# A change to a kernel

A Trainium2 kernel in raw Bass. Each change is traced through the code before it is run; then its result is given, and at the end why.

## The inputs

From the reference program:

~~~python
kernel_name = 'mk_cond_seq_d4_seqx_r4_53c734'
~~~

The reference program's inputs, by name, type and shape:

~~~text
x: float32 [32, 64, 512]
itok_B_17_1546: int32 [32]
itok_B_1_2: int32 [32]
_lenS: int32 [32]
L0_cond_Wq: float32 [512, 512]
L0_cond_Wk: float32 [512, 512]
L0_cond_Wv: float32 [512, 512]
L0_cond_Wp: float32 [512, 512]
L0_cond_bp: float32 [512]
L0_cond_cW1: float32 [512, 2048]
L0_cond_cb1: float32 [2048]
L0_cond_cW2: float32 [2048, 512]
L0_cond_cb2: float32 [512]
L0_cond_mW1: float32 [1024, 2048]
L0_cond_mb1: float32 [2048]
L0_cond_mW2: float32 [2048, 512]
L0_cond_mb2: float32 [512]
L1_cond_W_down: float32 [3, 512, 256]
L1_cond_b_down: float32 [3, 256]
L1_cond_W_up: float32 [3, 256, 512]
L1_cond_b_up: float32 [3, 512]
L1_cond_gamma: float32 [3, 512]
L1_cond_beta: float32 [3, 512]
L2_cond_Wq: float32 [512, 512]
L2_cond_Wk: float32 [512, 512]
L2_cond_Wv: float32 [512, 512]
L2_cond_Wp: float32 [512, 512]
L2_cond_bp: float32 [512]
L2_cond_cW1: float32 [512, 2048]
L2_cond_cb1: float32 [2048]
L2_cond_cW2: float32 [2048, 512]
L2_cond_cb2: float32 [512]
L2_cond_mW1: float32 [1024, 2048]
L2_cond_mb1: float32 [2048]
L2_cond_mW2: float32 [2048, 512]
L2_cond_mb2: float32 [512]
L3_cond_W_down: float32 [3, 512, 256]
L3_cond_b_down: float32 [3, 256]
L3_cond_W_up: float32 [3, 256, 512]
L3_cond_b_up: float32 [3, 512]
L3_cond_ln_w: float32 [3, 512]
L3_cond_ln_b: float32 [3, 512]
~~~

## The kernel

This version passes the check below. Parts that the changes do not touch are left out, as marked.

~~~python
from contextlib import ExitStack
import concourse.bass as bass
from concourse import mybir
F32 = mybir.dt.float32
F32R = mybir.dt.float32r
I32 = mybir.dt.int32
ALU = mybir.AluOpType
ACT = mybir.ActivationFunctionType
AX_X = mybir.AxisListType.X
P = 128
V = 512
KC = V // P
HID = 4 * V
BN = 256
ROLES = 3
BATCHES, SEQ = 32, 64
HALVES = 2
LAYERS = 2
PASSES = HALVES * LAYERS
T = BATCHES * SEQ // HALVES
NB = BATCHES // HALVES
TB = 512
NTB = T // TB
TILES = T // P
TPB = TB // P
GH = 256
MC = GH // P
NG = HID // GH
UNITS = 2 * NG
LOT = ROLES * KC * BN
RP = BN + 3 * V
SCALE = float(V) ** -0.5
EPS = 1e-5
CB1, MB1 = 0, HID // P
BP, CB2, MB2 = 2 * (HID // P), 2 * (HID // P) + KC, 2 * (HID // P) + 2 * KC
NBIAS = 2 * (HID // P) + 3 * KC
HI, LO = 0, 1
PRODUCTS = ((HI, HI), (HI, LO), (LO, HI))
P1, P2, P3, P4, P5, P6, P7 = range(7)
MADE = (P1, P5, P2, P6, P7, P4, P3)
PLACE = {i: n for n, i in enumerate(MADE)}
H00, H11, H10, H01 = range(4)
PLAIN = {(0, 0): P6, (0, 1): P7, (1, 0): P4, (1, 1): P3}
PLAIN_ORDER = (P6, P7, P4, P3)
QUADS = (H00, H10, H01, H11)
STRASSEN = UNITS - 2
BASE, KB = 16512, 1024
def cond_seq_kernel(nc, x_in, fuse_in, c1_in, c2_in, m1_in, m2_in, down_in, up_in, roles_in, bias_in, codes_in, role_in, out):
    with ExitStack() as ctx:
        def at(name, shape, dt, kb):
            return nc.alloc_sbuf_tensor_at(name, shape, dt, offset=BASE + int(kb * KB))
        def sem(name):
            return ctx.enter_context(nc.semaphore(name))
        fused = nc.dram_tensor("fused", (2 * LAYERS, P, 2 * KC * V), F32, kind="Internal").ap()
        xmid = nc.dram_tensor("xmid", (NTB, P, KC, TB), F32, kind="Internal").ap()
        XI, AC, AO, CO, HS, ZT, WT, CT = 0, 16, 32, 88, 144, 160, 168, 204
# ... lines 57 to 94 left out
        bias = at("bias", [P, LAYERS, NBIAS], F32, CT + 0.5)
# ... lines 96 to 103 left out
        stats = at("stats", [P, 2, 6], F32, CT + 2.375)
        mv = at("mv", [P, 2, 2], F32, CT + 2.4375)
# ... lines 106 to 108 left out
        psum = ctx.enter_context(nc.psum_tensor("psum", [P, 8, 512], F32))
# ... lines 110 to 123 left out
        def diagonal(h, c):
            return scores[batch_rows[h], :, c, h * SEQ:(h + 1) * SEQ]
        def a_halves(pair, f):
            return a_bank[pair][f][:, :].rearrange("p (i c q) -> p i c q", i=2, c=2)
        def a_part(b, pair, f):
            return acc[:, f, b * TB + pair * 256:b * TB + (pair + 1) * 256].rearrange("p (i q) -> p i q", i=2)
        def bank_a():
            return ps[0]
        def bank_b():
            return ps[1]
        def bank_c(u):
            return ps[6 + u % 2]
        d_out = ps[2:6]
        d_bank, u_bank, h_bank = [ps[6], ps[7]], [ps[0], ps[1], ps[5]], ps[2]
        back_bank = [ps[3], ps[4]] * (TILES // 2 - 1) + [ps[6], ps[7]]
        consts_in = sem("consts_in")
        x_loaded = [sem(f"x_loaded{b}") for b in range(NTB)]
        chunk_loaded = [sem(f"chunk_loaded{k}") for k in range(KC)]
        fuse_loaded = {n: [sem(f"fuse_loaded{n}_{o}") for o in range(2)] for n in range(1, 2 * LAYERS)}
        fuse_hi, fuse_lo, fuse_mm = sem("fuse_hi"), sem("fuse_lo"), sem("fuse_mm")
        fused_hi, fused_lo = sem("fused_hi"), sem("fused_lo")
        fuse_stored = [sem(f"fuse_stored{w}") for w in range(2)]
        fw_loaded = [sem(f"fw_loaded{w}") for w in range(2)]
        made = sem("made")
        codes_ready, oh_ready = sem("codes_ready"), sem("oh_ready")
        xs_hi, xs_lo = sem("xs_hi"), sem("xs_lo")
        t_done, t_hi, t_lo = sem("t_done"), sem("t_hi"), sem("t_lo")
        v_done, v_hi, v_lo = sem("v_done"), sem("v_hi"), sem("v_lo")
        s_done, s_half, ss_done, mx_done, sm_ready, ex_done = (sem(n) for n in ("s_done", "s_half", "ss_done", "mx_done", "sm_ready", "ex_done"))
        rs_done, ri_done, p_zeroed, p_ready = sem("rs_done"), sem("ri_done"), sem("p_zeroed"), sem("p_ready")
        pt_done, pt_hi, pt_lo = sem("pt_done"), sem("pt_hi"), sem("pt_lo")
        pv_done, a_half, a_sum = sem("pv_done"), sem("a_half"), sem("a_sum")
        op_hi = [sem(f"op_hi{i}") for i in range(7)]
        op_lo = [sem(f"op_lo{i}") for i in range(7)]
        t_made = {i: sem(f"t_made{i}") for i in (P5, P6, P7, P4)}
        x12_hi, x12_lo, x12_used = sem("x12_hi"), sem("x12_lo"), sem("x12_used")
        quad_done = sem("quad_done")
        w1_loaded, w2_loaded, xp_loaded = sem("w1_loaded"), sem("w2_loaded"), sem("xp_loaded")
        s1_made, s2_made, s3_made, s4_made = (sem(f"s{i}_made") for i in (1, 2, 3, 4))
        s_hi = [sem(f"s_hi{i}") for i in range(7)]
        s_lo = [sem(f"s_lo{i}") for i in range(7)]
        d_hi, d_lo = sem("d_hi"), sem("d_lo")
        prod = [sem(f"prod{i}") for i in range(7)]
        p1_copied, u2_done, u3_done = sem("p1_copied"), sem("u2_done"), sem("u3_done")
        z22_done, z21_done, z12_done = sem("z22_done"), sem("z21_done"), sem("z12_done")
        h_hi = [sem(f"h_hi{i}") for i in range(4)]
        h_lo = [sem(f"h_lo{i}") for i in range(4)]
        dn_done, acc_done, xadd_done = sem("dn_done"), sem("acc_done"), sem("xadd_done")
        dw_loaded, dw_hi, dw_lo = sem("dw_loaded"), sem("dw_hi"), sem("dw_lo")
        uw_loaded, uw_hi, uw_lo = sem("uw_loaded"), sem("uw_hi"), sem("uw_lo")
        xz_zeroed, hz_zeroed, xc_done, xz_hi, xz_lo = (sem(n) for n in ("xz_zeroed", "hz_zeroed", "xc_done", "xz_hi", "xz_lo"))
        tr_done, dp_done, hp_done, hg_done = (sem(n) for n in ("tr_done", "dp_done", "hp_done", "hg_done"))
        th_done, hz_hi, hz_lo, up_done, y_done = (sem(n) for n in ("th_done", "hz_hi", "hz_lo", "up_done", "y_done"))
        st_done, ag_done, ve_done, rstd_done = (sem(n) for n in ("st_done", "ag_done", "ve_done", "rstd_done"))
        yn_done, g_done, b_done = sem("yn_done"), sem("g_done"), sem("b_done")
        bd_loaded = [sem(f"bd_loaded{s}") for s in range(2)]
        gb_loaded = [sem(f"gb_loaded{s}") for s in range(2)]
        tb_done, x_back = sem("tb_done"), sem("x_back")
        xm_stored = sem("xm_stored")
        stored = [sem(f"stored{s}") for s in range(4)]
        fuse_raw = [[fraw0[:, o, :] for o in range(2)], [fraw1[:, o, :] for o in range(2)]]
        fuse_parts = [[fpart0[:, o, :, :] for o in range(2)], [fpart1[:, o, :, :] for o in range(2)]]
        fuse_bank = [ps[0:4], ps[4:8]]
        def fuse_n(n):
            return 2 * (KC + n)
        def fused_w(w, part):
            return fw[:, w, part, :].rearrange("p (k n) -> p k n", k=KC)
        def kind_of(u):
            return u // NG
        def w_block(u, m, k):
            return (w1m if kind_of(u) else w1c)[:, 2 * m + k, :]
        def slot(u, i):
            return (wsm if kind_of(u) else wsc)[:, PLACE[i], :, :]
        def plain(u):
            return u % NG == 0
        def units(p, u, i=None):
            if i in PLAIN_ORDER or i is None:
                return UNITS * p + u
            return strassen(p, u)
        def strassen(p, u):
            return STRASSEN * p + u - (u > 0) - (u > NG)
        def quads(p, kind, h):
            return 4 * (2 * p + kind) + QUADS.index(h) + 1
        def w_source(u, i):
            n = 4 * P if kind_of(u) else 2 * P
            if plain(u):
                return {PLAIN[m, k]: w_block(u, m, k) for m in range(2) for k in range(2)}[i]
            return {P1: w_block(u, 0, 0), P5: comb[:, 0:n], P6: comb[:, 0:n], P2: w_block(u, 0, 1),
                    P7: w_block(u, 1, 0), P4: w_block(u, 1, 1), P3: w_block(u, 0, 1)}[i]
        def x_block(k, b):
            return acc[:, 2 * k:2 * k + 2, b * TB:(b + 1) * TB]
        def op_source(kind, i):
            if i in (P1, P2, P3):
                return {P1: x_block(0, 0), P2: x_block(1, 0), P3: x_block(1, 1)}[i]
            return (cop_raw if kind else aop_raw)[:, i, LO, :, :]
        def x12(kind):
            return cop[:, P7 if kind else P4, :, :, :]
        def plain_bank(kind):
            return {H00: ps[0], H10: ps[6], H01: ps[1], H11: ps[7]} if kind else {H00: ps[2], H10: ps[3], H01: ps[4], H11: ps[5]}
        def h_place(h):
            return {H00: (0, 0), H11: (1, 1), H10: (1, 0), H01: (0, 1)}[h]
        def h_source(h, u):
            if plain(u):
                return plain_bank(kind_of(u))[h]
            return {H00: bank_a(), H11: zt[:, 2, :], H10: zt[:, 0, :], H01: zt[:, 1, :]}[h]
        def h_raw(h):
            return zt[:, {H00: 3, H11: 2, H10: 0, H01: 1}[h], :]
        block = ctx.enter_context(nc.Block())
        @block.sync
        def _(sp):
            for k in range(KC):
                for o in range(2):
                    sp.dma_start(fuse_raw[0][o][:, k * V:(k + 1) * V], fuse_in[0, o, :, k * V:(k + 1) * V]).then_inc(chunk_loaded[k], 16)
            for n in range(1, 2 * LAYERS):
                if n >= 2:
                    sp.wait_ge(fuse_lo, fuse_n(n - 2))
                for o in range(2):
                    sp.dma_start(fuse_raw[n % 2][o], fuse_in[n, o]).then_inc(fuse_loaded[n][o], 16)
                if n == 1:
                    sp.dma_start(bias[:, :, :], bias_in).then_inc(consts_in, 16)
                    sp.dma_start(codes_i[:, :], codes_in).then_inc(consts_in, 16)
                    sp.dma_start(roles[:, :], role_in).then_inc(consts_in, 16)
                    for b in range(NTB):
                        sp.dma_start(x[:, :, b * TB:(b + 1) * TB], x_in[0, b]).then_inc(x_loaded[b], 16)
            for n in range(2 * LAYERS):
                sp.wait_ge(fused_lo, KC * (n + 1))
                sp.dma_start(fused[n], fw[:, n % 2, :, :].rearrange("p l n -> p (l n)").bitcast(F32)).then_inc(fuse_stored[n % 2], 16)
            sp.wait_ge(consts_in, 48)
            def load_role(layer, half, i, cols, loaded):
                sp.nop(nofuse=True)
                for b in range(2):
                    r = sp.value_load(roles[0:1, bass.ds(half * NB + 2 * i + b, 1)], min_val=0, max_val=ROLES - 1)
                    sp.dma_start(rolep[i % 2][b * SEQ:(b + 1) * SEQ, cols],
                                 roles_in[layer, bass.ds(r, 1), cols].to_broadcast([SEQ, cols.stop - cols.start])).then_inc(loaded[i % 2], 16)
            def one_pass(half, layer):
                p = 2 * half + layer
                first = UNITS * p
                def load_w1(u):
                    g = u % NG
                    if kind_of(u):
                        sp.dma_start(w1m[:, :, :].rearrange("p b n -> p (b n)"), m1_in[layer, g]).then_inc(w1_loaded, 16)
                    else:
                        sp.dma_start(w1c[:, :, :].rearrange("p b n -> p (b n)"), c1_in[layer, g]).then_inc(w1_loaded, 16)
                def load_w2(u):
                    g = u % NG
                    sp.dma_start(w2[:, :], (m2_in if kind_of(u) else c2_in)[layer, g]).then_inc(w2_loaded, 16)
                def load_bd(i):
                    if i >= 2:
                        sp.wait_ge(hp_done, 8 * p + i - 1)
                    load_role(layer, half, i, slice(0, BN), bd_loaded)
                def load_gb(i):
                    if i >= 2:
                        sp.wait_ge(b_done, 8 * p + i - 1)
                    load_role(layer, half, i, slice(BN, RP), gb_loaded)
                def store(i):
                    if layer == 1:
                        sp.wait_ge(b_done, 8 * p + i + 1)
                        sp.dma_start(out[half * T + i * P:half * T + (i + 1) * P, :], y[i % 4]).then_inc(stored[i % 4], 16)
# ... lines 282 to 334 left out
            for w in range(2):
                sp.wait_ge(fuse_stored[w], 16 * LAYERS)
            for s in range(4):
                sp.wait_ge(stored[s], 16 * HALVES * TILES // 4)
        @block.gpsimd
        def _(pool):
            nc.gpsimd.memset(ident[:, :], 0.0).then_inc(made, 1)
            nc.gpsimd.iota(feat[:, :], [[P, KC]], base=0, channel_multiplier=1,
                           allow_small_or_imprecise_dtypes=True).then_inc(made, 1)
            nc.gpsimd.memset(mhalf[:, :], -0.5).then_inc(made, 1)
            pool.wait_ge(made, 1)
            nc.gpsimd.affine_select(out=ident[:, :], in_=ident[:, :], compare_op=ALU.not_equal, fill=1.0,
                                    base=0, pattern=[[-1, P]], channel_multiplier=1).then_inc(made, 1)
            def combine(p, u):
                n, e = UNITS * p + u, strassen(p, u)
                st = w_source(u, P5)
                pool.wait_ge(w1_loaded, 16 * (n + 1))
                if e:
                    pool.wait_ge(s_lo[P6], n)
                    pool.wait_ge(s4_made, e)
                nc.gpsimd.tensor_tensor(st, w_block(u, 1, 0), w_block(u, 1, 1), ALU.add).then_inc(s1_made, 1)
                pool.wait_ge(s1_made, e + 1)
                nc.gpsimd.tensor_tensor(w_block(u, 1, 0), w_block(u, 0, 0), w_block(u, 1, 0), ALU.subtract).then_inc(s3_made, 1)
                pool.wait_ge(s_lo[P5], e + 1)
                nc.gpsimd.tensor_tensor(st, st, w_block(u, 0, 0), ALU.subtract).then_inc(s2_made, 1)
                pool.wait_ge(s_lo[P2], e + 1)
                pool.wait_ge(s2_made, e + 1)
                nc.gpsimd.tensor_tensor(w_block(u, 0, 1), w_block(u, 0, 1), st, ALU.subtract).then_inc(s4_made, 1)
            for half in range(HALVES):
                for layer in range(LAYERS):
                    p = 2 * half + layer
                    pool.wait_ge(xs_lo, 2 * KC * p + 1)
                    nc.gpsimd.memset(pblk, 0.0).then_inc(p_zeroed, 1)
                    for u in range(UNITS):
                        if not plain(u):
                            combine(p, u)
                    for s in range(2):
                        pool.wait_ge(dn_done, 8 * UNITS * (p + 1) - 4 + 4 * s)
                        nc.gpsimd.memset(xz[:, s, :, :, 1, :].rearrange("p l k t -> p (l k) t").bitcast(F32), 0.0).then_inc(xz_zeroed, 1)
                    for a in (HI, LO):
                        for s in range(2):
                            nc.gpsimd.memset(hz[:, s, a, :, 1, :].bitcast(F32), 0.0).then_inc(hz_zeroed, 1)
                    for i in range(TILES):
                        e, s = 8 * p + i, i % 2
                        pool.wait_ge(ve_done, e + 1)
                        nc.gpsimd.tensor_tensor(rstd[:, s, :], veps[:, s, :], mhalf[:, :], ALU.pow).then_inc(rstd_done, 1)
                        pool.wait_ge(gb_loaded[s], 32 * (4 * p + i // 2 + 1))
                        pool.wait_ge(yn_done, e + 1)
                        nc.gpsimd.tensor_tensor(y[i % 4], y[i % 4], rolep[s][:, BN + V:BN + 2 * V], ALU.mult).then_inc(g_done, 1)
                        pool.wait_ge(g_done, e + 1)
                        nc.gpsimd.tensor_tensor(y[i % 4], y[i % 4], rolep[s][:, BN + 2 * V:BN + 3 * V], ALU.add).then_inc(b_done, 1)
                    if layer == 1:
                        for s in range(4):
                            pool.wait_ge(stored[s], 16 * (TILES // 4) * (half + 1))
        @block.tensor
        def _(pe):
            pe.wait_ge(made, 4)
            def product(out, pairs, start=True, stop=True, reopened=False):
                n, total = 0, 3 * len(pairs)
                for lhs, rhs, wait in pairs:
                    if wait is not None:
                        pe.wait_ge(*wait)
                    for a, b in PRODUCTS:
                        mm = nc.tensor.matmul(out, lhs(a), rhs(b), start=(start and n == 0), stop=(stop and n == total - 1),
                                              skip_group_check=reopened)
                        n += 1
                return mm
            for n in range(20):
                nc.tensor.transpose(ps[7][:, 0:P], ident[:, :], ident[:, :])
            for k in range(KC):
                pe.wait_ge(fuse_lo, 2 * (k + 1))
                u, w = fuse_parts[0]
                for c in range(KC):
                    mm = product(fuse_bank[0][c][:, :], [(lambda a: u[:, a, k * V + c * P:k * V + (c + 1) * P],
                                                          lambda a: w[:, a, k * V:(k + 1) * V], None)], k == 0, k == KC - 1)
                    if k == KC - 1:
                        mm.then_inc(fuse_mm, 1)
            for n in range(1, 2 * LAYERS):
                pe.wait_ge(fuse_lo, fuse_n(n))
                u, w = fuse_parts[n % 2]
                for c in range(KC):
                    if n >= 2:
                        pe.wait_ge(fused_lo, KC * (n - 2) + c + 1)
                    product(fuse_bank[n % 2][c][:, :], [
                        (lambda a, k=k: u[:, a, k * V + c * P:k * V + (c + 1) * P], lambda a, k=k: w[:, a, k * V:(k + 1) * V], None)
                        for k in range(KC)]).then_inc(fuse_mm, 1)
            pe.wait_ge(consts_in, 48)
            def weights_here(p, w):
                if p == 0:
                    pe.wait_ge(fused_lo, KC * (3 + w))
                else:
                    pe.wait_ge(fw_loaded[w], 16 * p)
            def attention(p, half, layer, b):
# ... lines 428 to 430 left out
                for j in range(KC):
# ... lines 432 to 437 left out
                    product(t_bank[j][:, :], [
                        (lambda a, k=k: fused_w(0, a)[:, k, j * P:(j + 1) * P], lambda c, k=k: xs[:, c, k, cols],
                         (xs_lo, 8 * p + KC * b + k + 1) if j == 0 else None) for k in range(KC)]).then_inc(t_done, 1)
                    if b == 0 and layer == 1 and j % 2:
                        turn_back(p - 1, half, TILES - 2 + j // 2)
                if b == 0:
                    pe.wait_ge(t_lo, 8 * p + 1)
                def values(i):
                    if b == 1 and i < 2:
                        pe.wait_ge(a_sum, 16 * p + 4 + i + 1)
                    if i >= 2:
                        pe.wait_ge(v_lo, 8 * p + TPB * b + i - 1)
                    product(v_bank[i % 2][:, :], [
                        (lambda a, k=k: xs[:, a, k, b * TB + i * P:b * TB + (i + 1) * P], lambda c, k=k: fused_w(1, c)[:, k, :], None)
                        for k in range(KC)]).then_inc(v_done, 1)
                def all_scores():
# ... lines 454 to 457 left out
                    for i in range(TPB):
                        out = s_bank[i // 2][:, (i % 2) * 256:(i % 2 + 1) * 256]
                        tile = slice(b * TB + i * P, b * TB + (i + 1) * P)
                        for j in range(KC):
# ... lines 462 to 465 left out
                            mm = nc.tensor.matmul(out[:, 0:P], tq[:, j // 2, LO, j % 2, i * P:(i + 1) * P], xs[:, HI, j, tile],
                                                  start=False, stop=(j == KC - 1))
                    mm.then_inc(s_done, 1)
                values(0)
                all_scores()
# ... lines 471 to 473 left out
                for i in range(TPB):
                    mm = nc.tensor.transpose(pt_bank[:, i * P:(i + 1) * P], pblk[:, i, :], ident[:, :])
                mm.then_inc(pt_done, 1)
                values(3)
                pe.wait_ge(pt_lo, 2 * p + b + 1)
                for pair in range(2):
                    pe.wait_ge(v_lo, 8 * p + TPB * b + 2 * pair + 2)
                    for f in range(KC):
                        for i in range(2 * pair, 2 * pair + 2):
# ... lines 483 to 485 left out
                            mm = nc.tensor.matmul(out[:, 0:P], val[:, LO, v_cols], val[:, HI, p_cols], start=False, stop=True)
                        mm.then_inc(pv_done, 1)
            def block_products(p, u, h, which, last):
                n, kind = UNITS * p + u, kind_of(u)
# ... lines 490 to 510 left out
                def tokens(k):
                    if b == 0:
                        return ops[:, (P1, P2)[k], :, :, :]
                    return ops[:, P3, :, :, :] if k else x12(which)
# ... lines 515 to 559 left out
            def terms(p, u, *which):
                for i in which:
                    if kind_of(u):
                        term(p, u, i, 0, False)
                        term(p, u, i, 1, True)
                    else:
                        term(p, u, i, 0, True)
# ... lines 567 to 600 left out
            def tile_roles(half, i):
                pe.nop(nofuse=True)
                return [pe.value_load(roles[0:1, bass.ds(half * NB + 2 * i + b, 1)], min_val=0, max_val=ROLES - 1)
                        for b in range(2)]
            def front(p, half, i):
# ... lines 606 to 616 left out
                for b in range(2):
                    for k in range(KC):
                        for a, c in PRODUCTS:
# ... lines 620 to 622 left out
                            n += 1
                mm.then_inc(dp_done, 1)
                if i >= 3:
                    pe.wait_ge(y_done, e - 2)
                for k in range(KC):
                    mm = nc.tensor.matmul(u_bank[i % 3][:, k * P:(k + 1) * P], xc[s][:, k, :], ident[:, :], start=(k == 0), stop=False,
                                          is_transpose=True)
                mm.then_inc(tr_done, 1)
                return r
            def turn_h(p, i):
                e, s = 8 * p + i, i % 2
                pe.wait_ge(hg_done, e + 1)
                if i == 0:
                    pe.wait_ge(acc_done, 8 * UNITS * (p + 1))
                else:
                    pe.wait_ge(hz_lo, e)
                for k in range(2):
                    mm = nc.tensor.transpose(h_bank[:, k * P:(k + 1) * P], hg[s][:, k * P:(k + 1) * P], ident[:, :])
                mm.then_inc(th_done, 1)
            def adapter_up(p, i, r):
                e, s = 8 * p + i, i % 2
# ... lines 644 to 648 left out
                for b in range(2):
                    for k in range(2):
                        for a, c in PRODUCTS:
# ... lines 652 to 654 left out
                            n += 1
                mm.then_inc(up_done, 1)
            def turn_back(p, half, i):
                pe.wait_ge(b_done, 8 * p + i + 1)
                if 2 <= i < TILES - 2:
                    pe.wait_ge(x_back, 8 * half + i - 1)
                for k in range(KC):
                    mm = nc.tensor.transpose(back_bank[i][:, k * P:(k + 1) * P], y[i % 4][:, k * P:(k + 1) * P], ident[:, :])
                mm.then_inc(tb_done, 1)
            for half in range(HALVES):
                for layer in range(LAYERS):
# ... lines 666 to 669 left out
                    r = {i: front(p, half, i) for i in range(2)}
                    turn_h(p, 0)
                    for i in range(TILES):
                        if i + 2 < TILES:
                            r[i + 2] = front(p, half, i + 2)
                        if i + 1 < TILES:
                            turn_h(p, i + 1)
                        if layer == 0 and 2 <= i < TILES - 1:
                            turn_back(p, half, i - 2)
                        adapter_up(p, i, r.pop(i))
                    if layer == 0:
                        turn_back(p, half, TILES - 3)
        @block.scalar
        def _(act):
            def operands(n):
                if n == 0:
                    for k in range(KC):
                        act.wait_ge(chunk_loaded[k], 32)
                        for o in range(2):
                            cols = slice(k * V, (k + 1) * V)
                            nc.scalar.activation(fuse_parts[0][o][:, HI, cols], fuse_raw[0][o][:, cols], ACT.Copy).then_inc(fuse_hi, 1)
                    return
                if n >= 2:
                    act.wait_ge(fuse_mm, KC * (n - 1))
                for o in range(2):
                    act.wait_ge(fuse_loaded[n][o], 16)
                    nc.scalar.activation(fuse_parts[n % 2][o][:, HI, :], fuse_raw[n % 2][o], ACT.Copy).then_inc(fuse_hi, 1)
            def results(n):
                for c in range(KC):
                    act.wait_ge(fuse_mm, KC * n + c + 1)
                    if n >= 2 and c == 0:
                        act.wait_ge(fuse_stored[n % 2], 16)
                    nc.scalar.activation(fw[:, n % 2, HI, c * V:(c + 1) * V], fuse_bank[n % 2][c][:, :], ACT.Copy).then_inc(fused_hi, 1)
            def split_block(p, half, layer, b, k):
                if layer == 0:
                    act.wait_ge(x_loaded[b], 16 * (half + 1))
                else:
                    act.wait_ge(x_back, 8 * half + TPB * (b + 1))
                if p == 0:
                    act.wait_ge(fuse_mm, KC * 3)
                cols = slice(b * TB, (b + 1) * TB)
                nc.scalar.activation(xs[:, HI, k, cols], x[:, k, cols], ACT.Copy).then_inc(xs_hi, 1)
            for n in range(3):
                operands(n)
# ... lines 714 to 721 left out
            def back(half, i):
                act.wait_ge(tb_done, 8 * half + i + 1)
                nc.scalar.activation(x[:, :, i * P:(i + 1) * P], back_bank[i][:, :].rearrange("p (k t) -> p k t", k=KC),
                                     ACT.Copy).then_inc(x_back, 1)
            def attention(p, half, layer, b):
                for j in range(KC):
                    act.wait_ge(t_done, 8 * p + KC * b + j + 1)
                    nc.scalar.activation(tq[:, j // 2, HI, j % 2, :], t_bank[j][:, :], ACT.Copy).then_inc(t_hi, 1)
                    if b == 0 and layer == 1 and j % 2:
                        back(half, TILES - 2 + j // 2)
                def values(i):
                    act.wait_ge(v_done, 8 * p + TPB * b + i + 1)
                    if b == 0 and i == 0 and layer == 0 and half:
                        for s in range(4):
                            act.wait_ge(stored[s], 16 * (TILES // 4) * half)
                    nc.scalar.activation(val[:, HI, i * V:(i + 1) * V], v_bank[i % 2][:, :], ACT.Copy).then_inc(v_hi, 1)
                values(0)
                if b == 0:
# ... lines 740 to 742 left out
                for h in range(2):
                    nc.scalar.activation(ex[batch_rows[h], :, :], diagonal(h, 1), ACT.Copy).then_inc(s_half, 1)
                act.wait_ge(sm_ready, 2 * p + b + 1)
                nc.scalar.activation(ex, sm, ACT.Exp, scale=SCALE).then_inc(ex_done, 1)
                values(1)
                values(2)
                act.wait_ge(pt_done, 2 * p + b + 1)
                nc.scalar.activation(val[:, HI, 2048:2560], pt_bank[:, :], ACT.Copy).then_inc(pt_hi, 1)
                values(3)
                for pair in range(2):
                    for f in range(KC):
                        act.wait_ge(pv_done, 16 * p + 8 * b + 4 * pair + f + 1)
                        nc.scalar.activation(a_part(b, pair, f), a_halves(pair, f)[:, :, 1, :], ACT.Identity,
                                             bias=bias[:, layer, BP + f:BP + f + 1]).then_inc(a_half, 1)
            def op_part(p, kind, i):
                if i in (P1, P2, P3):
                    if kind:
                        act.wait_ge(acc_done, 8 * (UNITS * p + NG - 1) + {P1: 2, P2: 4, P3: 8}[i])
                    else:
                        act.wait_ge(a_sum, 16 * p + {P1: 6, P2: 8, P3: 16}[i])
                else:
                    act.wait_ge(t_made[i], 2 * p + kind + 1)
                nc.scalar.activation((cop if kind else aop)[:, i, HI, :, :], op_source(kind, i), ACT.Copy).then_inc(op_hi[i], 1)
            def x12_part(p, kind):
                if kind:
                    act.wait_ge(acc_done, 8 * (UNITS * p + NG - 1) + 6)
                else:
                    act.wait_ge(a_sum, 16 * p + 14)
                nc.scalar.activation(x12(kind)[:, HI, :, :], x_block(0, 1), ACT.Copy).then_inc(x12_hi, 1)
            def weight_part(p, u, i):
                n, e = UNITS * p + u, strassen(p, u)
# ... lines 774 to 784 left out
                elif p:
                    act.wait_ge(up_done, 8 * p)
                nc.scalar.activation(slot(u, i)[:, HI, :], w_source(u, i), ACT.Copy).then_inc(s_hi[i], 1)
            def down_part(p, u):
                n = UNITS * p + u
                act.wait_ge(w2_loaded, 16 * (n + 1))
                if u:
                    act.wait_ge(dn_done, 8 * n)
                nc.scalar.activation(wd[:, HI, :, :].rearrange("p m n -> p (m n)"), w2[:, :], ACT.Copy).then_inc(d_hi, 1)
            def copy_p1(p, u):
                act.wait_ge(prod[P1], strassen(p, u) + 1)
                act.wait_ge(h_lo[H10], UNITS * p + u)
                nc.scalar.activation(zt[:, 0, :], bank_a()[:, :], ACT.Copy).then_inc(p1_copied, 1)
# ... lines 798 to 856 left out
            for half in range(HALVES):
                for layer in range(LAYERS):
# ... lines 859 to 867 left out
                    def split_x(i):
                        e, s = 8 * p + i, i % 2
                        act.wait_ge(xc_done, e + 1)
                        if i < 2:
                            act.wait_ge(dn_done, 8 * UNITS * (p + 1) - 4 + 4 * i)
                        else:
                            act.wait_ge(dp_done, e - 1)
                        nc.scalar.activation(xz[:, s, HI, :, 0:3:2, :], xc[s].rearrange("p k (b t) -> p k b t", b=2),
                                             ACT.Copy).then_inc(xz_hi, 1)
                    def gelu_h(i):
                        act.wait_ge(hp_done, 8 * p + i + 1)
                        nc.scalar.activation(hg[i % 2], hp[i % 2], ACT.Gelu).then_inc(hg_done, 1)
                    def split_h(i):
                        act.wait_ge(th_done, 8 * p + i + 1)
                        if i == 0:
                            act.wait_ge(dn_done, 8 * UNITS * (p + 1))
                        nc.scalar.activation(hz[:, i % 2, HI, :, 0:3:2, :], h_bank[:, 0:BN].rearrange("p (k b t) -> p k b t", k=2, b=2),
                                             ACT.Copy).then_inc(hz_hi, 1)
                    act.wait_ge(dw_loaded, 16 * (p + 1))
                    act.wait_ge(prod[P3], STRASSEN * (p + 1))
                    nc.scalar.activation(wdn[:, HI, :], raw_d[:, :], ACT.Copy).then_inc(dw_hi, 1)
                    split_x(0)
                    split_x(1)
                    act.wait_ge(uw_loaded, 16 * (p + 1))
                    nc.scalar.activation(wup[:, HI, :], raw_u[:, :], ACT.Copy).then_inc(uw_hi, 1)
                    gelu_h(0)
                    split_x(2)
# ... lines 895 to 904 left out
                            back(half, i - 2)
                        if i == TILES - 2:
                            if layer == 0:
                                for k in range(KC):
                                    split_block(p + 1, half, 1, 0, k)
                            elif half < HALVES - 1:
                                for k in range(KC):
                                    split_block(p + 1, half + 1, 0, 0, k)
                    if layer == 0:
                        back(half, TILES - 3)
        @block.vector
        def _(dve):
            def minus(out, a, hi):
                return nc.vector.tensor_tensor(out, a, hi.bitcast(F32), ALU.subtract)
            def operands(n):
                if n == 0:
                    for k in range(KC):
                        for o in range(2):
                            dve.wait_ge(fuse_hi, 2 * k + o + 1)
                            u, cols = fuse_parts[0][o], slice(k * V, (k + 1) * V)
                            minus(u[:, LO, cols], fuse_raw[0][o][:, cols], u[:, HI, cols]).then_inc(fuse_lo, 1)
                    return
                for o in range(2):
                    dve.wait_ge(fuse_hi, fuse_n(n) - 1 + o)
                    u = fuse_parts[n % 2][o]
                    minus(u[:, LO, :], fuse_raw[n % 2][o], u[:, HI, :]).then_inc(fuse_lo, 1)
            def results(n):
                for c in range(KC):
                    dve.wait_ge(fused_hi, KC * n + c + 1)
                    cols = slice(c * V, (c + 1) * V)
                    minus(fw[:, n % 2, LO, cols], fuse_bank[n % 2][c][:, :], fw[:, n % 2, HI, cols]).then_inc(fused_lo, 1)
            operands(0)
            operands(1)
            dve.wait_ge(consts_in, 48)
            nc.vector.tensor_copy(codes[:, :], codes_i[:, :]).then_inc(codes_ready, 1)
            dve.wait_ge(codes_ready, 1)
            dve.wait_ge(made, 4)
            for layer in range(LAYERS):
                for k in range(KC):
                    nc.vector.tensor_scalar(oh[:, layer, k, :], codes[:, :], feat[:, k:k + 1],
                                            bias[:, layer, CB2 + k:CB2 + k + 1], ALU.is_equal, ALU.add).then_inc(oh_ready, 1)
            operands(2)
            results(0)
            operands(3)
            results(1)
            results(2)
            def split_block(p, b, k):
                dve.wait_ge(xs_hi, 8 * p + KC * b + k + 1)
                cols = slice(b * TB, (b + 1) * TB)
                minus(xs[:, LO, k, cols], x[:, k, cols], xs[:, HI, k, cols]).then_inc(xs_lo, 1)
            for k in range(KC):
                split_block(0, 0, k)
            results(3)
            def attention(p, layer, b):
                for j in range(KC):
                    dve.wait_ge(t_hi, 8 * p + KC * b + j + 1)
                    minus(tq[:, j // 2, LO, j % 2, :], t_bank[j][:, :], tq[:, j // 2, HI, j % 2, :]).then_inc(t_lo, 1)
                def values(i):
                    dve.wait_ge(v_hi, 8 * p + TPB * b + i + 1)
                    minus(val[:, LO, i * V:(i + 1) * V], v_bank[i % 2][:, :], val[:, HI, i * V:(i + 1) * V]).then_inc(v_lo, 1)
                values(0)
                if b == 0:
# ... lines 967 to 969 left out
                for h in range(2):
                    dve.wait_ge(s_half, 4 * p + 2 * b + h + 1)
                    nc.vector.tensor_tensor(sm[rows[h], :, :], diagonal(h, 0), ex[rows[h], :, :], ALU.add).then_inc(ss_done, 1)
                dve.wait_ge(ss_done, 4 * p + 2 * b + 2)
                nc.vector.tensor_reduce(mx[:, :], sm, AX_X, ALU.max).then_inc(mx_done, 1)
                dve.wait_ge(mx_done, 2 * p + b + 1)
                nc.vector.tensor_tensor(sm, sm, mx[:, :].unsqueeze(2).to_broadcast([P, TPB, SEQ]), ALU.subtract).then_inc(sm_ready, 1)
                dve.wait_ge(ex_done, 2 * p + b + 1)
                nc.vector.tensor_reduce(rsum[:, :], ex, AX_X, ALU.add).then_inc(rs_done, 1)
                dve.wait_ge(rs_done, 2 * p + b + 1)
                nc.vector.reciprocal(rinv[:, :], rsum[:, :]).then_inc(ri_done, 1)
                dve.wait_ge(ri_done, 2 * p + b + 1)
                dve.wait_ge(p_zeroed, p + 1)
# ... lines 983 to 987 left out
                dve.wait_ge(pt_hi, 2 * p + b + 1)
                minus(val[:, LO, 2048:2560], pt_bank[:, :], val[:, HI, 2048:2560]).then_inc(pt_lo, 1)
                values(3)
                for pair in range(2):
                    for f in range(KC):
                        dve.wait_ge(a_half, 16 * p + 8 * b + 4 * pair + f + 1)
                        nc.vector.tensor_tensor(a_part(b, pair, f), a_halves(pair, f)[:, :, 0, :], a_part(b, pair, f), ALU.add).then_inc(a_sum, 1)
            def difference(p, kind, i):
                if kind:
# ... lines 997 to 1007 left out
                right = {P5: x_block(0, 0), P6: op_source(kind, P5), P7: x_block(0, 1), P4: op_source(kind, P6)}[i]
                nc.vector.tensor_tensor(op_source(kind, i), left, right, ALU.subtract).then_inc(t_made[i], 1)
            def op_part(p, kind, i):
                dve.wait_ge(op_hi[i], 2 * p + kind + 1)
                if i == P5:
                    dve.wait_ge(t_made[P6], 2 * p + kind + 1)
                if i == P6:
                    dve.wait_ge(t_made[P4], 2 * p + kind + 1)
                ops = cop if kind else aop
                minus(ops[:, i, LO, :, :], op_source(kind, i), ops[:, i, HI, :, :]).then_inc(op_lo[i], 1)
            def x12_part(p, kind):
                dve.wait_ge(x12_hi, 2 * p + kind + 1)
                minus(x12(kind)[:, LO, :, :], x_block(0, 1), x12(kind)[:, HI, :, :]).then_inc(x12_lo, 1)
            def weight_part(p, u, i):
                dve.wait_ge(s_hi[i], units(p, u, i) + 1)
                minus(slot(u, i)[:, LO, :], w_source(u, i), slot(u, i)[:, HI, :]).then_inc(s_lo[i], 1)
            def down_part(p, u):
                dve.wait_ge(d_hi, UNITS * p + u + 1)
                minus(wd[:, LO, :, :].rearrange("p m n -> p (m n)"), w2[:, :], wd[:, HI, :, :].rearrange("p m n -> p (m n)")).then_inc(d_lo, 1)
            def hidden(p, u, h):
                m, b = h_place(h)
                dve.wait_ge(h_hi[h], UNITS * p + u + 1)
                minus(hs[:, b, LO, m, :], h_raw(h), hs[:, b, HI, m, :]).then_inc(h_lo[h], 1)
            def make_u2(p, u):
                e = strassen(p, u)
                dve.wait_ge(p1_copied, e + 1)
                dve.wait_ge(prod[P6], e + 1)
                dve.wait_ge(h_lo[H01], UNITS * p + u)
                nc.vector.tensor_tensor(zt[:, 1, :], bank_b()[:, :], zt[:, 0, :], ALU.add).then_inc(u2_done, 1)
            def make_z22(p, u):
                e = strassen(p, u)
                dve.wait_ge(prod[P7], e + 1)
                dve.wait_ge(h_lo[H11], UNITS * p + u)
                nc.vector.tensor_tensor(zt[:, 2, :], bank_b()[:, :], zt[:, 0, :], ALU.add).then_inc(u3_done, 1)
                dve.wait_ge(prod[P5], e + 1)
                dve.wait_ge(u3_done, e + 1)
                nc.vector.tensor_tensor(zt[:, 2, :], bank_c(u)[:, :], zt[:, 2, :], ALU.add).then_inc(z22_done, 1)
            def make_z21(p, u):
                dve.wait_ge(prod[P4], strassen(p, u) + 1)
                nc.vector.tensor_tensor(zt[:, 0, :], bank_b()[:, :], zt[:, 0, :], ALU.add).then_inc(z21_done, 1)
            def make_z12(p, u):
                dve.wait_ge(prod[P3], strassen(p, u) + 1)
                dve.wait_ge(u2_done, strassen(p, u) + 1)
                nc.vector.tensor_tensor(zt[:, 1, :], bank_c(u)[:, :], zt[:, 1, :], ALU.add).then_inc(z12_done, 1)
# ... lines 1052 to 1065 left out
            def add_x(p, layer, u):
                n = NG * p + u - NG
                o, b = (u - NG) % KC, (u - NG) // KC
                dst = acc[:, o, b * TB:(b + 1) * TB]
                dve.wait_ge(xp_loaded, 16 * (n + 1))
                dve.wait_ge(acc_done, 8 * (UNITS * p + u))
                nc.vector.scalar_tensor_tensor(out=dst, in0=dst, scalar=bias[:, layer, MB2 + o:MB2 + o + 1],
                                               in1=xp[:, :], op0=ALU.add, op1=ALU.add).then_inc(xadd_done, 1)
# ... lines 1074 to 1133 left out
            for half in range(HALVES):
                for layer in range(LAYERS):
# ... lines 1136 to 1144 left out
                    def clip(i):
                        if i >= 2:
                            dve.wait_ge(tr_done, 8 * p + i - 1)
                        nc.vector.tensor_scalar(xc[i % 2], acc[:, :, i * P:(i + 1) * P], 0.0, 1.0, ALU.max, ALU.min).then_inc(xc_done, 1)
                    def split_x(i):
                        s = i % 2
                        dve.wait_ge(xz_hi, 8 * p + i + 1)
                        minus(xz[:, s, LO, :, 0:3:2, :], xc[s].rearrange("p k (b t) -> p k b t", b=2), xz[:, s, HI, :, 0:3:2, :]).then_inc(xz_lo, 1)
                    def params(i):
                        return 32 * (4 * p + i // 2 + 1)
                    def h_bias(i):
                        dve.wait_ge(bd_loaded[i % 2], params(i))
                        dve.wait_ge(dp_done, 8 * p + i + 1)
                        if i >= 2:
                            dve.wait_ge(hg_done, 8 * p + i - 1)
                        nc.vector.tensor_tensor(hp[i % 2], d_bank[i % 2][:, 0:BN], rolep[i % 2][:, 0:BN], ALU.add).then_inc(hp_done, 1)
                    def split_h(i):
                        s = i % 2
                        dve.wait_ge(hz_hi, 8 * p + i + 1)
                        minus(hz[:, s, LO, :, 0:3:2, :], h_bank[:, 0:BN].rearrange("p (k b t) -> p k b t", k=2, b=2),
                              hz[:, s, HI, :, 0:3:2, :]).then_inc(hz_lo, 1)
                    def row_stats(i):
                        e, s = 8 * p + i, i % 2
                        dve.wait_ge(gb_loaded[s], params(i))
                        dve.wait_ge(up_done, e + 1)
                        rows = y[i % 4]
                        if i >= 4:
                            if layer == 0:
                                dve.wait_ge(tb_done, 8 * half + i - 3)
                            else:
                                dve.wait_ge(stored[i % 4], 16 * (2 * half + i // 4))
                        nc.vector.tensor_tensor(rows, u_bank[i % 3][:, :], rolep[s][:, BN:BN + V], ALU.add).then_inc(y_done, 1)
                        dve.wait_ge(y_done, e + 1)
                        nc.vector.bn_stats(stats[:, s, :], rows).then_inc(st_done, 1)
                        dve.wait_ge(st_done, e + 1)
                        dve.nop(nofuse=True)
                        nc.vector.bn_aggr(mv[:, s, :], stats[:, s, :]).then_inc(ag_done, 1)
                        dve.wait_ge(ag_done, e + 1)
                        nc.vector.tensor_scalar(veps[:, s, :], mv[:, s, 1:2], EPS, None, ALU.add).then_inc(ve_done, 1)
                    def normalise(i):
                        s = i % 2
                        dve.wait_ge(rstd_done, 8 * p + i + 1)
                        nc.vector.tensor_scalar(y[i % 4], y[i % 4], mv[:, s, 0:1], rstd[:, s, :], ALU.subtract, ALU.mult).then_inc(yn_done, 1)
                    last = UNITS - 1
                    add(p, layer, last, 0, *range(KC))
                    dve.wait_ge(dw_hi, p + 1)
                    minus(wdn[:, LO, :], raw_d[:, :], wdn[:, HI, :]).then_inc(dw_lo, 1)
                    dve.wait_ge(xadd_done, NG * (p + 1))
                    dve.wait_ge(acc_done, 8 * UNITS * (p + 1) - 4)
                    clip(0)
                    split_x(0)
                    clip(1)
                    add(p, layer, last, 1, *range(KC))
# ... lines 1198 to 1204 left out
                    split_h(0)
                    minus(wup[:, LO, LOT // 2:LOT], raw_u[:, LOT // 2:LOT], wup[:, HI, LOT // 2:LOT]).then_inc(uw_lo, 1)
                    for i in range(TILES):
                        if i == TILES - 2:
# ... lines 1209 to 1227 left out
def _chunks(w):
    import numpy as np
    r, n = w.shape
    return np.ascontiguousarray(w.reshape(r // P, P, n).transpose(1, 0, 2).reshape(P, -1))
def kernel(**inputs):
# ... lines 1233 to 1238 left out
    def blocked(w):
        parts = w.shape[0] // V
        w = w.reshape(parts, 2, 2, P, NG, MC, P)
        return np.ascontiguousarray(w.transpose(4, 3, 5, 1, 0, 2, 6).reshape(NG, P, -1))
    def grouped(w):
        return np.stack([_chunks(w[g * GH:(g + 1) * GH]) for g in range(NG)])
    def columns(b):
        return b.reshape(-1, P).T
# ... lines 1247 to 1264 left out
    args = [nc.dram_tensor(n, v.shape, mybir.dt.from_np(v.dtype), kind="ExternalInput").ap() for n, v in arrays.items()]
    args.append(nc.dram_tensor("out", (BATCHES * SEQ, V), F32, kind="ExternalOutput").ap())
# ... lines 1267 to 1270 left out
~~~

## The check

Each version is built for the chip and then run in the instruction-level simulator with its race detector on. The run must end, and the outputs must be finite and agree with the reference within bounds. A version can fail by a data race, a semaphore race, a deadlock, NaN or inf, wrong values, a read of memory that it has not written, or a refusal by the build. The simulator fills memory that was never written with NaN and refuses most reads of bytes that still belong to an earlier tile. The race detector takes semaphore waits and drains, with what follows from them, as order. Queue order serves between TensorE's matmuls and transposes, except in the row-tile case below; on another engine it does not order a compute instruction's write after an earlier compute instruction's read, whatever the distance. It also counts as data races, when nothing orders them, two engines on one PSUM bank and 32-partition quadrant, reads included; two matmuls from different row tiles of one tiling mode into one bank and quadrant; and two Pool instructions in which different Q7 cores both read or both write the same 16 partitions, the cores being counted from each operand's start partition. A wait on an engine's compute instruction covers its earlier compute instructions. Most reads of SBUF or PSUM bytes last written under another tensor's name are refused, padding included.

## Change 1, to the kernel above

~~~diff
--- before.py
+++ after.py
@@ -139,7 +139,7 @@
         consts_in = sem("consts_in")
         x_loaded = [sem(f"x_loaded{b}") for b in range(NTB)]
         chunk_loaded = [sem(f"chunk_loaded{k}") for k in range(KC)]
-        fuse_loaded = {n: [sem(f"fuse_loaded{n}_{o}") for o in range(2)] for n in range(1, 2 * LAYERS)}
+        fuse_loaded = {n: [sem(f"fuse_loaded{n}_{o}") for o in range(2)] for n in range(2, 2 * LAYERS)}
         fuse_hi, fuse_lo, fuse_mm = sem("fuse_hi"), sem("fuse_lo"), sem("fuse_mm")
         fused_hi, fused_lo = sem("fused_hi"), sem("fused_lo")
         fuse_stored = [sem(f"fuse_stored{w}") for w in range(2)]
@@ -185,7 +185,7 @@
         fuse_parts = [[fpart0[:, o, :, :] for o in range(2)], [fpart1[:, o, :, :] for o in range(2)]]
         fuse_bank = [ps[0:4], ps[4:8]]
         def fuse_n(n):
-            return 2 * (KC + n)
+            return 2 * KC * (n + 1) if n < 2 else 4 * KC + 2 * (n - 1)
         def fused_w(w, part):
             return fw[:, w, part, :].rearrange("p (k n) -> p k n", k=KC)
         def kind_of(u):
@@ -231,14 +231,16 @@
         block = ctx.enter_context(nc.Block())
         @block.sync
         def _(sp):
-            for k in range(KC):
-                for o in range(2):
-                    sp.dma_start(fuse_raw[0][o][:, k * V:(k + 1) * V], fuse_in[0, o, :, k * V:(k + 1) * V]).then_inc(chunk_loaded[k], 16)
+            for n in range(2):
+                for k in range(KC):
+                    for o in range(2):
+                        cols = slice(k * V, (k + 1) * V)
+                        sp.dma_start(fuse_raw[n][o][:, cols], fuse_in[n, o, :, cols]).then_inc(chunk_loaded[k], 16)
             for n in range(1, 2 * LAYERS):
                 if n >= 2:
                     sp.wait_ge(fuse_lo, fuse_n(n - 2))
-                for o in range(2):
-                    sp.dma_start(fuse_raw[n % 2][o], fuse_in[n, o]).then_inc(fuse_loaded[n][o], 16)
+                    for o in range(2):
+                        sp.dma_start(fuse_raw[n % 2][o], fuse_in[n, o]).then_inc(fuse_loaded[n][o], 16)
                 if n == 1:
                     sp.dma_start(bias[:, :, :], bias_in).then_inc(consts_in, 16)
                     sp.dma_start(codes_i[:, :], codes_in).then_inc(consts_in, 16)
@@ -401,15 +403,16 @@
                 return mm
             for n in range(20):
                 nc.tensor.transpose(ps[7][:, 0:P], ident[:, :], ident[:, :])
-            for k in range(KC):
-                pe.wait_ge(fuse_lo, 2 * (k + 1))
-                u, w = fuse_parts[0]
-                for c in range(KC):
-                    mm = product(fuse_bank[0][c][:, :], [(lambda a: u[:, a, k * V + c * P:k * V + (c + 1) * P],
-                                                          lambda a: w[:, a, k * V:(k + 1) * V], None)], k == 0, k == KC - 1)
-                    if k == KC - 1:
-                        mm.then_inc(fuse_mm, 1)
-            for n in range(1, 2 * LAYERS):
+            for n in range(2):
+                u, w = fuse_parts[n]
+                for k in range(KC):
+                    pe.wait_ge(fuse_lo, 2 * KC * n + 2 * (k + 1))
+                    for c in range(KC):
+                        mm = product(fuse_bank[n][c][:, :], [(lambda a: u[:, a, k * V + c * P:k * V + (c + 1) * P],
+                                                              lambda a: w[:, a, k * V:(k + 1) * V], None)], k == 0, k == KC - 1)
+                        if k == KC - 1:
+                            mm.then_inc(fuse_mm, 1)
+            for n in range(2, 2 * LAYERS):
                 pe.wait_ge(fuse_lo, fuse_n(n))
                 u, w = fuse_parts[n % 2]
                 for c in range(KC):
@@ -682,15 +685,14 @@
         @block.scalar
         def _(act):
             def operands(n):
-                if n == 0:
+                if n < 2:
                     for k in range(KC):
-                        act.wait_ge(chunk_loaded[k], 32)
+                        act.wait_ge(chunk_loaded[k], 32 * (n + 1))
                         for o in range(2):
                             cols = slice(k * V, (k + 1) * V)
-                            nc.scalar.activation(fuse_parts[0][o][:, HI, cols], fuse_raw[0][o][:, cols], ACT.Copy).then_inc(fuse_hi, 1)
+                            nc.scalar.activation(fuse_parts[n][o][:, HI, cols], fuse_raw[n][o][:, cols], ACT.Copy).then_inc(fuse_hi, 1)
                     return
-                if n >= 2:
-                    act.wait_ge(fuse_mm, KC * (n - 1))
+                act.wait_ge(fuse_mm, KC * (n - 1))
                 for o in range(2):
                     act.wait_ge(fuse_loaded[n][o], 16)
                     nc.scalar.activation(fuse_parts[n % 2][o][:, HI, :], fuse_raw[n % 2][o], ACT.Copy).then_inc(fuse_hi, 1)
@@ -917,12 +919,12 @@
             def minus(out, a, hi):
                 return nc.vector.tensor_tensor(out, a, hi.bitcast(F32), ALU.subtract)
             def operands(n):
-                if n == 0:
+                if n < 2:
                     for k in range(KC):
                         for o in range(2):
-                            dve.wait_ge(fuse_hi, 2 * k + o + 1)
-                            u, cols = fuse_parts[0][o], slice(k * V, (k + 1) * V)
-                            minus(u[:, LO, cols], fuse_raw[0][o][:, cols], u[:, HI, cols]).then_inc(fuse_lo, 1)
+                            dve.wait_ge(fuse_hi, 2 * KC * n + 2 * k + o + 1)
+                            u, cols = fuse_parts[n][o], slice(k * V, (k + 1) * V)
+                            minus(u[:, LO, cols], fuse_raw[n][o][:, cols], u[:, HI, cols]).then_inc(fuse_lo, 1)
                     return
                 for o in range(2):
                     dve.wait_ge(fuse_hi, fuse_n(n) - 1 + o)
~~~

### Trace

Step 1. The diff, hunk by hunk.
- `fuse_loaded` loses its n = 1 entry; keys are now 2 and 3, two semaphores each.
- `fuse_n` changes from `2 * (KC + n)` to `2 * KC * (n + 1) if n < 2 else 4 * KC + 2 * (n - 1)`; it serves waits on `fuse_lo` and `fuse_hi`.
- SP: the loads of `fuse_raw[1][o]` become eight chunk DMAs, which increment `chunk_loaded[k]`, the same four semaphores as the n = 0 chunks. In the later loop the whole-matrix loads run only for n >= 2.
- PE: the chunked loop covers n = 0 and 1, with banks `fuse_bank[0]` (ps 0 to 3) and `fuse_bank[1]` (ps 4 to 7). The old loop starts at n = 2.
- ACT: `operands(1)` becomes chunked, waiting for `32 * (n + 1)` on `chunk_loaded[k]`.
- DVE: `operands(1)` becomes chunked, waiting on `fuse_hi`, incrementing `fuse_lo` eight times.

Step 2. `fuse_loaded` without key 1. The uses are `sp.dma_start(...).then_inc(fuse_loaded[n][o], 16)`, now under `if n >= 2:`, and `act.wait_ge(fuse_loaded[n][o], 16)`, reached only when n >= 2 because the n < 2 branch returns. No printed line looks up key 1.

Step 3. Do the new counts agree with `fuse_n`? `operands(0)` on DVE makes KC * 2 = 8 increments of `fuse_lo`, `operands(1)` makes another 8, then `operands(2)` and `operands(3)` make 2 each. The totals are 8, 16, 18, 20. `fuse_n(0)` = 8, `fuse_n(1)` = 16, `fuse_n(2)` = 16 + 2 = 18, `fuse_n(3)` = 16 + 4 = 20. They agree.
For `fuse_hi`, ACT makes the same increments. DVE at n = 1, k = 0, o = 0 waits for 8 + 0 + 0 + 1 = 9; at k = 3, o = 1 for 8 + 6 + 1 + 1 = 16. At n = 2 it waits for `fuse_n(2) - 1 + o` = 17 and 18. Each wait names exactly its own increment.

Step 4. SP's reload of the raw buffers. At n = 2 it waits for `fuse_lo` >= 8, the end of DVE's reads of `fuse_raw[0]`; each of those followed ACT's read of the same chunk through `fuse_hi`. At n = 3 it waits for 16, the end of the reads of `fuse_raw[1]`. Both reloads are ordered.

Step 5. PE, n = 1. The wait is `2 * KC * n + 2 * (k + 1)`: 10 at k = 0, 12 at k = 1, 16 at k = 3. At 10 both parts of chunk 0 of u and w have been split. `u` and `w` come from `fuse_parts[1]`. Each bank 4 to 7 gets start at k = 0 and stop at k = 3, and the four groups lie in four different banks, so no start flag clears the bits of another open group. The lambdas are called inside `product` at once, so k and c are current. The warm-up transposes into `ps[7]` precede on the same queue, and the Trainium skill's PSUM page states that matmuls start and complete in program order.
`fuse_mm` rises 5 to 8 at k = 3 in order of c, as `results(1)` needs with `KC * n + c + 1`. For ACT's `operands(2)`, which overwrites `fuse_parts[0]`, the wait is 4 * 1 = 4: all n = 0 products. For `operands(3)`, the wait is 8, all n = 1 products. DVE's writes of the LO half come after `fuse_hi`, hence behind that wait as well.

Step 6. Could a cycle arise? ACT's `operands(1)` needs only the chunk DMAs, which SP issues before any wait. DVE's `operands(1)` needs only ACT. PE's n = 1 products need only DVE, apart from PE's earlier wait on `made`. Nothing waits for a later instruction of its own chain, so no deadlock shows.

Step 7. Now `chunk_loaded[k]`. The issuing loop is:
`for n in range(2): for k in range(KC): for o in range(2): ... sp.dma_start(fuse_raw[n][o][:, cols], ...).then_inc(chunk_loaded[k], 16)`.
For k = 0 the increments come from four DMAs: (n, o) = (0,0), (0,1), (1,0), (1,1), 16 each, 64 in all. SP has no `wait_ge` between the n = 0 and the n = 1 rounds; the first wait on SP is `sp.wait_ge(fuse_lo, fuse_n(n - 2))` at n = 2, after all 16 chunk DMAs and the constants. So all four can be in flight on one semaphore.
ACT at n = 0, k = 0 waits for `chunk_loaded[0]` >= 32. Before the change the semaphore reached 32 only when both of its DMAs had landed in full. Does 32 still mean that the two n = 0 chunks have landed?

Step 8. Would the queue order answer the question? All sixteen go out from SP in order, n = 0 first. The Trainium skill's DMA page says that completion is not FIFO per issuing engine, that nothing orders DMAs across the 16 engines, and that two DMAs in flight on one semaphore let a later one's early engine completions fill the count. On that statement, (1,0) can supply some or all of the 32 while (0,1) still lacks engines. For example 16 from (0,0), 12 from (0,1) and 4 from (1,0) meet the wait with part of `fuse_raw[0][1]` not landed. The distance of six other chunk DMAs between (0,1) and (1,0) of one k is not an order. The question stays open and becomes a fault: different increments can meet the wait of 32.

Step 9. Does anything hold the n = 1 chunks back until ACT has passed its wait at 32? No: ACT increments `fuse_hi` and DVE `fuse_lo`, and SP reads neither before issuing them. The same holds for k = 1, 2 and 3. The n = 1 wait for 64 is the full total and is sound by itself.
By comparison, `consts_in` also has three DMAs, but every printed wait on it asks for 48, its total.

Step 10. The consequence for data: ACT's copy of `fuse_raw[0][o][:, cols]` is then not ordered after its DMA write, which is also a possible unordered access or a read of unwritten bytes. The root is the semaphore, whose count at the wait is ambiguous, and the check lists a semaphore race among the ways to fail. In a run where the DMAs happen to land in order the values would be right, so wrong values or NaN are less likely as the first report.

Step 11. Omitted lines may use `fuse_lo` or `chunk_loaded` elsewhere; no printed line depends on that.

Step 12. Weighing. The counts, banks and reuse of buffers all close. The one fault is `act.wait_ge(chunk_loaded[k], 32 * (n + 1))` at n = 0 with 64 of increments in flight on the same semaphore. It stands on every schedule as a missing order and meets the first ACT wait, at k = 0. The forecast is a semaphore race; a data race on `fuse_raw[0]` is the second candidate.

Verdict before the run: it fails with a semaphore race (chance of passing: 6 in 100).

### Result

The version failed with a semaphore race.

~~~text
SemaphoreRace: Activation (I-20251) waits for semaphore $103 chunk_loaded0 >= 32, which can be met by SP (I-104) (incremented it to 16), SP (I-105) (incremented it to 32) and also by SP (I-105) (incremented it to 32), SP (I-112) (incremented it to 48): on hardware the wait may pass after either.
~~~

## Trying a fix

Steps 7 to 9 found this: the message's wait on chunk_loaded0 >= 32 is Activation's at n = 0, k = 0; SP's I-104 and I-105 are its two counted chunk DMAs, and I-112 is the first n = 1 chunk for k = 0. Each round needs its own semaphores.

~~~diff
--- before.py
+++ after.py
@@ -139,6 +139,6 @@
         consts_in = sem("consts_in")
         x_loaded = [sem(f"x_loaded{b}") for b in range(NTB)]
-        chunk_loaded = [sem(f"chunk_loaded{k}") for k in range(KC)]
-        fuse_loaded = {n: [sem(f"fuse_loaded{n}_{o}") for o in range(2)] for n in range(2, 2 * LAYERS)}
+        chunk_loaded = [[sem(f"chunk_loaded{n}_{k}") for k in range(KC)] for n in range(2)]
+        fuse_loaded = {n: chunk_loaded[n % 2][0:2] for n in range(2, 2 * LAYERS)}
         fuse_hi, fuse_lo, fuse_mm = sem("fuse_hi"), sem("fuse_lo"), sem("fuse_mm")
         fused_hi, fused_lo = sem("fused_hi"), sem("fused_lo")
@@ -236,5 +236,5 @@
                     for o in range(2):
                         cols = slice(k * V, (k + 1) * V)
-                        sp.dma_start(fuse_raw[n][o][:, cols], fuse_in[n, o, :, cols]).then_inc(chunk_loaded[k], 16)
+                        sp.dma_start(fuse_raw[n][o][:, cols], fuse_in[n, o, :, cols]).then_inc(chunk_loaded[n][k], 16)
             for n in range(1, 2 * LAYERS):
                 if n >= 2:
@@ -688,5 +688,5 @@
                 if n < 2:
                     for k in range(KC):
-                        act.wait_ge(chunk_loaded[k], 32 * (n + 1))
+                        act.wait_ge(chunk_loaded[n][k], 32)
                         for o in range(2):
                             cols = slice(k * V, (k + 1) * V)
@@ -695,5 +695,5 @@
                 act.wait_ge(fuse_mm, KC * (n - 1))
                 for o in range(2):
-                    act.wait_ge(fuse_loaded[n][o], 16)
+                    act.wait_ge(fuse_loaded[n][o], 48)
                     nc.scalar.activation(fuse_parts[n % 2][o][:, HI, :], fuse_raw[n % 2][o], ACT.Copy).then_inc(fuse_hi, 1)
             def results(n):
~~~

Every wait for 32 now counts both DMAs of its own round. Four semaphores are added and the four of fuse_loaded go, so the total of 154 printed ones stays. The whole-matrix loads reuse chunk semaphores: SP issues them after fuse_lo >= 8 or 16, hence after the waits for 32, and 48 is the full total. The risk is a left-out use of either name or a fault hidden by the race; both look small. Chance of passing: 91 in 100.

The patched version passed the check.

The pass confirms the cause. The patch cures the fault and adds no order between the rounds, though it was not run on a chip. It gives up no overlap and no part of the change, and no other printed place needs mending. "Each round needs its own semaphores" is too strong: an SP wait between the rounds would also order them, at the cost of their overlap. The reuse at 48 was not tested alone.

## Why change 1 failed

The deciding rule is in the Trainium skill's DMA page: DMAs in flight on one semaphore fill each other's count, completion is not FIFO per issuing engine, and each in-flight slot should have its own semaphore. Before the change each chunk semaphore had two DMAs, so 32 was its full total. The page reports stale data on trn2 from such sharing, so a chip could be harmed too; this kernel's harm was not run.

The trace in hindsight. The forecast was right. Step 7 found the four DMAs on one semaphore, and step 8 decided the case.

Step 8 is false in one phrase: "(1,0) can supply some or all of the 32". One DMA adds 16, so (1,0) can supply at most 16; the example 16 + 12 + 4 = 32 is sound.

The data race named second in steps 10 and 12 was not reported; the patched version removes its cause. The ranking of wrong values and NaN in step 10 was a guess.

The patched version also shows when sharing is safe. Its whole-matrix loads reuse chunk semaphores, but each increment comes after the waits for 32, and the later wait for 48 asks for the full total.

To carry over. When a change sends a second round of DMAs to a semaphore already in use, check, for each wait, that every increment it does not count is ordered after the wait or after the increments it counts; issue order does not make a partial count mean the first round.
